# A change to a kernel

A Trainium2 kernel in raw Bass. Each change is traced through the code before it is run; then its result is given, and at the end why.

## The inputs

The reference program's inputs, by name, type and shape:

~~~text
x: float32 [8, 512, 256]
ctx_1024: float32 [8, 64, 256]
mask_BxS2_bf1: bool [8, 64]
mask_Bx1x1xS2_ff1: float32 [8, 1, 1, 64]
mask_SxS2_ik1: int32 [512, 64]
g_xattn: float32 [4]
g_ffn: float32 [4]
L0_xattn_Wq: float32 [256, 256]
L0_xattn_bq: float32 [256]
L0_xattn_Wkv: float32 [256, 512]
L0_xattn_bkv: float32 [512]
L0_xattn_Wo: float32 [256, 256]
L0_xattn_bo: float32 [256]
L0_ffn_gamma_light: float32 [256]
L0_ffn_wq_light: float32 [256, 512]
L0_ffn_wkv_light: float32 [256, 1024]
L0_ffn_wo_light: float32 [512, 256]
L0_ffn_q_routing_token: float32 [256]
L0_ffn_kv_routing_token: float32 [256]
L0_ffn_gamma_heavy: float32 [256]
L0_ffn_wq_heavy: float32 [256, 512]
L0_ffn_wkv_heavy: float32 [1024, 256]
L0_ffn_wo_heavy: float32 [512, 256]
L1_xattn_Wq: float32 [256, 256]
L1_xattn_bq: float32 [256]
L1_xattn_Wk: float32 [256, 256]
L1_xattn_bk: float32 [256]
L1_xattn_Wv: float32 [256, 256]
L1_xattn_bv: float32 [256]
L1_xattn_Wo: float32 [256, 256]
L1_xattn_bo: float32 [256]
L1_ffn_ln_gamma: float32 [256]
L1_ffn_ln_beta: float32 [256]
L1_ffn_fc1_q: int32 [256, 1024]
L1_ffn_fc1_scales: float32 [2, 1024]
L1_ffn_fc1_bias: float32 [1024]
L1_ffn_fc2_q: int32 [1024, 256]
L1_ffn_fc2_scales: float32 [8, 256]
L1_ffn_fc2_bias: float32 [256]
L2_xattn_Wq: float32 [256, 256]
L2_xattn_bq: float32 [256]
L2_xattn_Wk: float32 [256, 256]
L2_xattn_bk: float32 [256]
L2_xattn_Wv: float32 [256, 256]
L2_xattn_bv: float32 [256]
L2_ffn_wf: float32 [256, 256]
L2_ffn_uf: float32 [256, 256]
L2_ffn_bf: float32 [256]
L2_ffn_wi: float32 [256, 256]
L2_ffn_ui: float32 [256, 256]
L2_ffn_bi: float32 [256]
L2_ffn_wc: float32 [256, 256]
L2_ffn_uc: float32 [256, 256]
L2_ffn_bc: float32 [256]
L2_ffn_wo: float32 [256, 256]
L2_ffn_uo: float32 [256, 256]
L2_ffn_bo: float32 [256]
L2_ffn_in_c: float32 [256]
L3_xattn_w_q: float32 [256, 256]
L3_xattn_b_q: float32 [256]
L3_xattn_w_k: float32 [256, 256]
L3_xattn_b_k: float32 [256]
L3_xattn_w_v: float32 [256, 256]
L3_xattn_b_v: float32 [256]
L3_xattn_w_o: float32 [256, 256]
L3_xattn_b_o: float32 [256]
L3_ffn_gate_w: float32 [8, 256]
L3_ffn_rms_w: float32 [256]
L3_ffn_W1: float32 [8, 704, 256]
L3_ffn_W2: float32 [8, 704, 256]
L3_ffn_W3: float32 [8, 256, 704]
~~~

## The kernel

This version passes the check below. Parts that the changes do not touch are left out, as marked.

~~~python
from contextlib import ExitStack
from math import exp
import concourse.bass as bass
from concourse import mybir
import numpy as np
F32 = mybir.dt.float32
BF16 = mybir.dt.bfloat16
I32 = mybir.dt.int32
U8 = mybir.dt.uint8
ALU = mybir.AluOpType
ACT = mybir.ActivationFunctionType
AX_X = mybir.AxisListType.X
P = 128
B, S, D = 8, 512, 256
TB = S // P
NT = B * TB
KD = D // P
SC = 64
NH, HD = 16, 16
HH = NH // KD
NP = HH // 2
G = 4
GR = P // G
VW = HD + 1
LN_EPS = 1e-5
STAGES = ["L0_xattn", "L0_ffn", "L1_xattn", "L1_ffn", "L2_xattn", "L2_ffn", "L3_xattn", "L3_ffn"]
NE, DE = 8, 704
KE = -(-DE // P)
HE = DE // 2
MOE_TILES = 2 * B * S // P + NE - 1
E_N = 2 * KD * DE + KE * D
MOE_N = 3400
def shape_constants():
# ... lines 34 to 37 left out
    half = np.arange(2)
    for name, scale in (("of_head8", 64 ** -0.5), ("of_head4", 0.25)):
# ... lines 40 to 65 left out
def constant_columns():
    at, cols = 0, {}
# ... lines 68 to 73 left out
CONST_AT, CONST_N = constant_columns()
W_N, A_N = 9216, 17100
# ... lines 76 to 85 left out
        self.tensor, self.at, self.end = tensor, first, end
    def take(self, *shape):
        n = 1
        for s in shape:
            n *= s
        ap = self.tensor[:, self.at:self.at + n]
        self.at += n
        assert self.at <= self.end, (self.at, self.end)
        if len(shape) == 2:
            ap = ap.rearrange("p (a b) -> p a b", b=shape[1])
        elif len(shape) == 3:
            ap = ap.rearrange("p (a b c) -> p a b c", b=shape[1], c=shape[2])
        elif len(shape) == 4:
            ap = ap.rearrange("p (a b c d) -> p a b c d", b=shape[1], c=shape[2], d=shape[3])
        return ap
class Order:
    def __init__(self, eng, sem):
        self.eng, self.sem, self.base, self.k, self.i, self.per = eng, sem, 0, 0, None, 0
    def mark(self, ins):
        ins.then_inc(self.sem, 1)
        self.k += 1
    def turn(self, i, per):
        self.base, self.i, self.per, self.k = self.base + self.k, i, per, 0
# ... lines 109 to 111 left out
    def settle(self, back=0):
        v = self.base + self.k - back
        self.eng.wait_ge(self.sem, v if self.i is None else self.i * self.per + v)
class Names:
    pass
def flamingo_kernel(nc, T, out, stages):
    ctx = ExitStack()
    with ctx:
# ... lines 120 to 130 left out
            def take(name):
                if len(taken) < len(held):
                    num = held[len(taken)].num
                    nc.release_semaphore(held[len(taken)])
                    held[len(taken)] = nc.alloc_semaphore(name=name, num=num)
                else:
                    held.append(nc.alloc_semaphore(name=name))
                taken.append(held[len(taken)].num)
                numbers[k % 2] = taken
                return held[len(taken) - 1]
            return take
        x_all = sb("x_all", [P, NT + TB, D])
        consts = sb("consts", [P, CONST_N])
        ctx2T = sb("ctx2T", [P, KD, B, 2 * SC])
        tg = sb("tg", [P, 8])
        minus_half = sb("minus_half", [P, TB])
# ... lines 147 to 149 left out
        xnT = sb("xnT", [P, KD, S])
        stats = sb("stats", [P, TB, 6])
        mean_var = sb("mean_var", [P, TB, 2])
        var_eps = sb("var_eps", [P, TB])
        rstd = sb("rstd", [P, TB])
        moe_small = sb("moe_small", [P, MOE_N])
        PS = ctx.enter_context(nc.psum_tensor("PS", [P, 8, 512], F32))
        def const(name, rows=P):
            at, n = CONST_AT[name]
            return consts[0:rows, at:at + n]
        ident = const("ident")
# ... lines 161 to 167 left out
        x_updated = sem("x_updated")
        zeros_ready = sem("zeros_ready")
        sems_cleared = sem("sems_cleared")
        spare = sem("spare")
# ... lines 172 to 176 left out
        for k, name in enumerate(stages):
# ... lines 178 to 182 left out
            half = STAGES.index(name) % 2
# ... lines 184 to 204 left out
        def dve_layernorm(dve, order, s, i, last_read=None):
            for t in range(TB):
                order.mark(dve.bn_stats(stats[:, t, :], x_all[:, i * TB + t, :]))
            order.settle()
            dve.sem_inc(spare, 1)
            for t in range(TB):
                order.mark(dve.bn_aggr(mean_var[:, t, :], stats[:, t, :]))
            order.settle()
            dve.tensor_scalar(var_eps[:], mean_var[:, :, 1], LN_EPS, None, ALU.add).then_inc(s.var_ready, 1)
            dve.wait_ge(s.rstd_ready, i + 1)
            dve.wait_ge(s.xnT_psum, KD * i)
            if last_read is not None:
                dve.wait_ge(*last_read)
            for t in range(TB):
                dve.tensor_scalar(xn[:, t, :], x_all[:, i * TB + t, :], mean_var[:, t, 0:1], rstd[:, t:t + 1],
                                  ALU.subtract, ALU.mult).then_inc(s.ln_ready, 1)
# ... lines 221 to 235 left out
        LN_MARKS = 2 * TB
# ... lines 237 to 246 left out
        def pool_rstd(pool, s, i):
            pool.wait_ge(s.var_ready, i + 1)
            nc.gpsimd.tensor_tensor(rstd[:], var_eps[:], minus_half[:], ALU.pow).then_inc(s.rstd_ready, 1)
        def pe_transpose_xn(pe, s, i, banks=(0, 1), src=None, ready=None):
            src = xn if src is None else src
            for k in range(KD):
                for t in range(TB):
                    if k == 0:
                        pe.wait_ge(ready or s.ln_ready, TB * i + t + 1)
                    last = nc.tensor.transpose(PS[:, banks[k], t * P:(t + 1) * P], src[:, t, k * P:(k + 1) * P], ident)
                last.then_inc(s.xnT_psum, 1)
        def act_copy_xnT(act, s, i, banks=(0, 1)):
            for k in range(KD):
                act.wait_ge(s.xnT_psum, KD * i + k + 1)
                nc.scalar.activation(xnT[:, k, :], PS[:, banks[k], :], ACT.Copy).then_inc(s.xnT_ready, 1)
        env = Names()
        env.LN_MARKS, env.PS, env.act_copy_xnT, env.const = LN_MARKS, PS, act_copy_xnT, const
        env.ctx2T, env.dve_layernorm, env.ident, env.mean_var = ctx2T, dve_layernorm, ident, mean_var
        env.minus_half, env.nc, env.ones_bf = minus_half, nc, ones_bf
        env.pe_transpose_xn, env.pool_rstd, env.rstd, env.spare = pe_transpose_xn, pool_rstd, rstd, spare
        env.stage_start, env.stats, env.var_eps, env.x_all = stage_start, stats, var_eps, x_all
        env.x_updated, env.xn, env.xnT, env.zeros_ready = x_updated, xn, xnT, zeros_ready
        env.x_loaded = x_loaded
        env.pool_order, env.ln_stats, env.ln_variance, env.ln_apply = pool_order, ln_stats, ln_variance, ln_apply
        def load_x(sp, b):
            sp.dma_start(x_all[:, b * TB:(b + 1) * TB, :], T["x"][b].rearrange("(t p) d -> p t d", p=P)).then_inc(x_loaded[min(b, 2)], 16)
        def clear_sems(sp, k):
            for lo, hi in runs(clears[k]):
                last = sp.sem_clear(range(lo, hi))
            last.then_inc(sems_cleared, 1)
        env.clear_sems, env.sems_cleared = clear_sems, sems_cleared
        @block.sync
        def _(sp):
            for k, s in enumerate(plans):
                if k > 0:
                    sp.wait_ge(x_updated, NT * k)
                if k >= 2 and not s.handed:
                    clear_sems(sp, k)
                if s.name == "L1_xattn":
                    clear_sems(sp, k + 1)
                if k == 0:
                    for dst, src in s.first_loads:
                        sp.dma_start(dst, src).then_inc(s.keys_loaded, 16)
                    load_x(sp, 0)
                    for dst, src in s.loads:
                        sp.dma_start(dst, src).then_inc(s.weights_loaded, 16)
                    for b in range(1, B):
                        load_x(sp, b)
                for later in plans[k + 1:k + 2]:
                    for dst, src in later.first_loads:
                        sp.dma_start(dst, src).then_inc(later.keys_loaded, 16)
                    for dst, src in later.loads:
# ... lines 299 to 304 stand in the diff
                    if later.handed and later.front:
                        for entered in (s.xnT_psum, s.xnT_ready, s.ln_ready, s.rstd_ready):
                            sp.wait_ge(entered, 1)
                        clear_sems(sp, k + 1)
        @block.gpsimd
        def _(pool):
            nc.gpsimd.memset(minus_half[:], -0.5).then_inc(pool_order, 1)
            pool.wait_ge(pool_order, 1)
            order = Order(pool, pool_order)
            order.k = 1
            for s in plans:
                stage_start(pool, s)
                s.pool(pool, order, env, s)
        @block.scalar
        def _(act):
# ... lines 320 to 323 left out
            act.dma_start(tg[:, 0:4], T["g_xattn"].rearrange("(a n) -> a n", a=1).broadcast_to([P, 4])).then_inc(gates_loaded, 16)
            act.dma_start(tg[:, 4:8], T["g_ffn"].rearrange("(a n) -> a n", a=1).broadcast_to([P, 4])).then_inc(gates_loaded, 16)
            act.wait_ge(gates_loaded, 32)
            nc.scalar.activation(tg[:], tg[:], ACT.Tanh).then_inc(gates_ready, 1)
            for k in range(KD):
                act.wait_ge(ctx_psum, k + 1)
                src = PS[:, k, :].rearrange("p (b s) -> p b s", s=SC)
                for e in range(2):
                    nc.scalar.activation(ctx2T[:, k, :, e * SC:(e + 1) * SC], src, ACT.Copy).then_inc(ctx_ready, 1)
# ... lines 333 to 363 left out
    take = s.w.take
    s.wq, s.wk, s.wv, s.wo = take(KD, D), take(KD, D), take(KD, D), take(KD, D)
    s.bq, s.bk, s.bv, s.bo = take(KD), take(KD), take(D), take(D)
    s.of_head, s.minus_max, s.sums = take(2), take(KD, P), take(GR)
# ... lines 368 to 387 left out
    s.kT = take(KD, B * SC)
    s.vbd = take(B, D)
    s.max, s.maxT = take(S), take(S)
    take = s.a.take
# ... lines 392 to 394 left out
    s.mean_var, s.var_eps, s.rstd = take(NT, 2), take(NT), take(NT)
    s.probsT = take(KD, 4, S)
# ... lines 397 to 400 left out
        s.a.at = s.previous.back_end
    if s.masked:
        s.keep = take(B * SC)
# ... lines 404 to 408 left out
    s.handed = s.previous if L != "L0" else None
# ... lines 410 to 412 left out
    s.sems = {n: sem(f"{s.name}_{n}") for n in (
        "k_psum", "k_ready", "v_psum", "v_ready", "keys", "zeroed", "setup", "q_psum", "q_ready", "swap_psum", "swap_read", "q_roped",
        "scores", "max_ready", "maxT_psum", "maxT_ready", "shifted_psum", "exp_ready", "pv_psum",
        "den_psum", "recip_ready", "o_ready", "y_psum", "biased")}
# ... lines 417 to 424 left out
def wait_for(eng, sem, value):
    if not (isinstance(value, int) and value <= 0):
        eng.wait_ge(sem, value)
def all_turns(eng, turn, order=None, marks=0):
    turn(0, 0, first=True)
    with eng.Fori(0, (B - 2) // 2) as j:
        if order is not None:
            order.turn(j, 2 * marks)
        turn(2 * j + 1, 1)
        turn(2 * j + 2, 0)
    if order is not None:
        order.end((B - 2) // 2)
    turn(B - 1, 1, ahead=False)
    turn(B, 0, ahead=False, drain=True)
BANK_O, BANK_DEN, BANK_M = 4, 5, 6
def xattn_pe(pe, e, s):
    PS, nc = e.PS, e.nc
# ... lines 442 to 446 left out
        last.then_inc(s.sems["k_psum"], 1)
# ... lines 448 to 451 left out
        pe.wait_ge(s.sems["k_ready"], KD)
# ... lines 453 to 456 left out
        wait_for(pe, s.sems["v_ready"], 2 * (p - 1))
# ... lines 458 to 461 left out
        last.then_inc(s.sems["v_psum"], 1)
# ... lines 463 to 478 left out
    def scores(b, f):
# ... lines 480 to 483 left out
        wait_for(pe, s.sems["exp_ready"], 2 * (b - 1) + f)
# ... lines 485 to 496 left out
        last.then_inc(s.sems["scores"], 1)
# ... lines 498 to 500 left out
            pe.wait_ge(s.sems["v_ready"], B)
# ... lines 502 to 517 left out
    def values(b, f):
        if b == 0 and f == 0:
            pe.wait_ge(s.sems["v_ready"], B)
        pe.wait_ge(s.sems["exp_ready"], 2 * b + f + 1)
        wait_for(pe, s.sems["o_ready"], KD * b + f)
        for c in range(G):
            at = (G * f + c) * GR
# ... lines 525 to 544 left out
    if m:
        yT = routing_yT(e)
    def turn_y(b):
        pe.wait_ge(m.sems["y_ready"], TB * (b + 1))
# ... lines 549 to 569 left out
        nc.tensor.matmul(out, e.const("before"), m.picked[:, TB * NE:(2 * TB + 1) * NE], start=True, stop=False)
# ... lines 571 to 581 left out
        now, before, old, route, place = turn_of(s, n)
# ... lines 583 to 661 left out
    u.rows = T["unit_rows"].rearrange("(b t p) d -> b p t d", p=P, t=TB)
    c = Carver(small, 0, MOE_N)
    u.sum, u.minus_mean, u.ssq, u.rstd, u.n2 = (c.take(NT) for _ in range(5))
    u.rnorm, u.scale, u.norm, u.shift, u.raw, u.dots = (c.take(NT) for _ in range(6))
    u.first = c.at
    u.unit = c.take(2, TB, D)
    u.end = c.at + S
    u.sems = {n: sem(f"{s.name}_unit_{n}") for n in ("summed", "mean", "squared", "scaled", "ready", "product", "dot", "dots")}
# ... lines 670 to 680 left out
def unit_rows(act, e, u, b):
    act.wait_ge(u.sems["scaled"], b + 1)
    for t in range(TB):
        n = b * TB + t
        e.nc.scalar.activation(u.unit[:, b % 2, t, :], e.x_all[:, n, :], ACT.Identity, bias=u.shift[:, n:n + 1],
                             scale=u.scale[:, n:n + 1]).then_inc(u.sems["ready"], 1)
# ... lines 687 to 690 left out
        e.nc.scalar.activation(tile, tile, ACT.Copy, accum_out=u.raw[:, b * TB + t:b * TB + t + 1]).then_inc(u.sems["dot"], 1)
# ... lines 692 to 700 left out
def xattn_act(act, order, e, s):
    PS, nc = e.PS, e.nc
    handed = s.handed if s.front else None
# ... lines 704 to 707 left out
        act.wait_ge(s.sems["k_psum"], f + 1)
        nc.scalar.activation(s.kT[:, f, :], PS[:, s.k_bank + f, :], ACT.Identity, bias=s.bk[:, f:f + 1]).then_inc(s.sems["k_ready"], 1)
# ... lines 710 to 713 left out
    def query(b, f):
# ... lines 715 to 718 left out
        nc.scalar.activation(s.raw[:, f, :] if s.rope else s.qT[:, b % 3, f, :], PS[:, BANK_M + f, :], ACT.Identity,
                             bias=s.bq[:, f:f + 1]).then_inc(s.sems["q_ready"], 1)
    def exponentials(b, f):
        act.wait_ge(s.sems["shifted_psum"], 2 * b + f + 1)
        bias = dict(bias=s.bias_of_key[:, s.of_turn[b]:s.of_turn[b] + 1]) if s.masked else {}
        nc.scalar.activation(s.probsT[:, f, :, :], PS[:, 0:G, :], ACT.Exp, **bias).then_inc(s.sems["exp_ready"], 1)
# ... lines 725 to 729 left out
        yT = routing_yT(e)
# ... lines 731 to 756 left out
                                 bias=m.shift[:, b % 2, t:t + 1], scale=m.scale[:, b % 2, t:t + 1]).then_inc(m.sems["y_ready"], 1)
# ... lines 758 to 761 left out
                                 scale=m.res_scale[:, b % 2, t:t + 1]).then_inc(m.sems["residual"], 1)
        act.wait_ge(m.sems["residual"], TB * (b + 1))
# ... lines 764 to 804 left out
        now, before, old, route, place = turn_of(s, n)
# ... lines 806 to 840 left out
def xattn_dve(dve, order, e, s):
    PS = e.PS
    handed = s.handed if s.front else None
    def stats(b):
# ... lines 845 to 881 left out
    dve.wait_ge(s.sems["k_ready"], KD)
# ... lines 883 to 903 left out
    def place_values(p):
        dve.wait_ge(s.sems["v_psum"], p + 1)
        dve.wait_ge(s.sems["zeroed"], 2)
        src = PS[:, BANK_O + p % 2, :].rearrange("p (b j e d) -> p b j e d", b=2, e=2, d=HD)
        dst = s.vbd[:, 2 * p:2 * p + 2, :].rearrange("p b (j e d) -> p b j e d", e=2, d=HD)
        bv = s.bv.rearrange("p (o j e d) -> p o j e d", o=1, e=2, d=HD)
# ... lines 910 to 912 left out
                .then_inc(s.sems["v_ready"], 1)
# ... lines 914 to 925 left out
        dve.wait_ge(s.sems["scores"], 2 * b + f + 1)
# ... lines 927 to 1013 left out
    def norm_scales(b):
        par = b % 2
        dve.wait_ge(m.sems["norm_rstd"], b + 1)
        wait_for(dve, m.sems["residual"], TB * (b - 1))
# ... lines 1018 to 1031 left out
    dve.tensor_scalar(s.gbo, s.bo, s.gate, None, ALU.mult).then_inc(s.sems["setup"], 1)
# ... lines 1033 to 1038 left out
        now, before, old, route, place = turn_of(s, n)
        last = route and n >= B + 2
# ... lines 1041 to 1093 left out
def xattn_pool(pool, order, e, s):
# ... lines 1095 to 1105 left out
    handed = s.handed if m else None
# ... lines 1107 to 1120 left out
    pool.wait_ge(s.sems["setup"], 1)
# ... lines 1122 to 1131 left out
        wait_for(pool, m.sems["residual"], TB * (b - 1))
        nc.gpsimd.tensor_tensor(m.rstd[:, b % 2, :, :].rearrange("p c t -> p (c t)"), m.var.rearrange("p c t -> p (c t)"),
                                m.minus_half, ALU.pow).then_inc(m.sems["norm_rstd"], 1)
    def row_ends(b):
        y, par = m.y_rows[b % Y_BUFS], b % 2
        pool.wait_ge(m.sems["share_ready"], b + 1)
        pool.wait_ge(m.sems["y_ready"], TB * (b + 1))
# ... lines 1139 to 1169 left out
        nc.gpsimd.tensor_tensor(u.shift[:, c], u.minus_mean[:, c], u.scale[:, c], ALU.mult).then_inc(u.sems["scaled"], 1)
# ... lines 1171 to 1177 left out
                    .then_inc(c.sems["setup"], 1)
# ... lines 1179 to 1211 left out
    for n in range(s.turns):
        now, before, old, route, place = turn_of(s, n)
# ... lines 1214 to 1221 left out
        if place:
            if now:
                pool.wait_ge(s.sems["scores"], 2 * n + 2)
# ... lines 1225 to 1228 left out
FF = 1024
KF = FF // P
def plan_ffn1(s, T, sem, small):
    take = s.w.take
    s.w1, s.w2 = take(KD, FF), take(KF, D)
    s.sc1, s.sc2 = take(KD, FF), take(KF, D)
    s.b1, s.gamma, s.beta, s.b2 = take(KF), take(KD), take(KD), take(D)
    n = {c: T["L1_ffn_" + c] for c in ("q1", "q2", "sc1", "sc2", "b1", "gamma", "beta", "b2")}
    s.q1, s.q2 = s.w1.bitcast(I32), s.w2.bitcast(I32)
    s.loads += [(s.q1, n["q1"].rearrange("p (k n) -> p k n", k=KD)), (s.q2, n["q2"].rearrange("p (k n) -> p k n", k=KF)),
                (s.sc1.rearrange("p k n -> p (k n)"), n["sc1"].broadcast_to([P, KD * FF])),
                (s.sc2.rearrange("p k n -> p (k n)"), n["sc2"].broadcast_to([P, KF * D])),
                (s.b1, n["b1"]), (s.gamma, n["gamma"]), (s.beta, n["beta"]), (s.b2, n["b2"].broadcast_to([P, D]))]
    take = s.a.take
    s.yT = take(KF, S)
    s.a.at = s.previous.recip_end
    s.xng, s.hT = take(TB, D), take(KD, S)
# ... lines 1246 to 1291 stand in the diff
    if w == 0:
        dve.wait_ge(s.weights_loaded, 16 * len(s.loads))
        order.mark(dve.scalar_tensor_tensor(s.w1, s.q1, 128.0, s.sc1, ALU.subtract, ALU.mult))
        order.mark(dve.tensor_scalar(s.half_gate, s.gate, 0.5, None, ALU.mult))
    else:
        order.mark(dve.scalar_tensor_tensor(s.w2, s.q2, 128.0, s.sc2, ALU.subtract, ALU.mult))
        order.settle()
        dve.tensor_scalar(s.gb2, s.b2, s.half_gate, None, ALU.mult).then_inc(s.sems["setup"], 1)
def ffn1_first_norm(dve, order, e, s, i):
    dve.wait_ge(e.x_updated, s.x_before - NT + TB * (i + 1))
    for t in range(TB):
        order.mark(dve.bn_stats(e.stats[:, t, :], e.x_all[:, (B - 1 - i) * TB + t, :]))
    order.settle()
    for t in range(TB):
        order.mark(dve.bn_aggr(e.mean_var[:, t, :], e.stats[:, t, :]))
    order.settle()
    dve.tensor_scalar(e.var_eps[:], e.mean_var[:, :, 1], LN_EPS, None, ALU.add).then_inc(s.var_ready, 1)
def ffn1_second_norm(dve, order, e, s, i):
    dve.wait_ge(s.rstd_ready, i + 1)
    wait_for(dve, s.xnT_psum, KD * i)
    wait_for(dve, s.sems["residual"], 2 * i)
    for t in range(TB):
        dve.tensor_scalar(e.xn[:, t, :], e.x_all[:, (B - 1 - i) * TB + t, :], e.mean_var[:, t, 0:1], e.rstd[:, t:t + 1],
                          ALU.subtract, ALU.mult).then_inc(s.ln_ready, 1)
    dve.wait_ge(s.ln_ready, TB * (i + 1))
    for t in range(TB):
        order.mark(dve.bn_stats(e.stats[:, t, :], e.xn[:, t, :]))
    order.settle()
    for t in range(TB):
        order.mark(dve.bn_aggr(e.mean_var[:, t, :], e.stats[:, t, :]))
    order.settle()
    dve.tensor_scalar(e.var_eps[:], e.mean_var[:, :, 1], LN_EPS, None, ALU.add).then_inc(s.sems["var2_ready"], 1)
def ffn1_rows(dve, order, e, s, i):
    dve.wait_ge(s.sems["rstd2_ready"], i + 1)
    for t in range(TB):
        dve.tensor_scalar(s.hn[:, t, :], e.xn[:, t, :], e.mean_var[:, t, 0:1], e.rstd[:, t:t + 1],
# ... lines 1328 to 1347 stand in the diff
        pool.wait_ge(s.sems["var2_ready"], i + 1)
        nc.gpsimd.tensor_tensor(e.rstd[:], e.var_eps[:], e.minus_half[:], ALU.pow).then_inc(s.sems["rstd2_ready"], 1)
    front(0)
    gate = s.gate.rearrange("p (o d) -> p o d", o=1).broadcast_to([P, TB, D])
    bias = s.gb2.rearrange("p (o d) -> p o d", o=1).broadcast_to([P, TB, D])
    for i in range(B):
        tiles = e.x_all[:, (B - 1 - i) * TB:(B - i) * TB, :]
        pool.wait_ge(s.sems["hn_ready"], TB * (i + 1))
        nc.gpsimd.tensor_tensor(s.xng, e.xn[:], gate, ALU.mult).then_inc(s.sems["residual"], 1)
        pool.wait_ge(s.sems["residual"], 2 * i + 1)
# ... lines 1358 to 1363 stand in the diff
    take = s.w.take
    s.wq, s.wk, s.wv = take(KD, D), take(KD, D), take(KD, D)
    s.bq, s.bk, s.bv = take(KD), take(KD), take(D)
    s.mask = take(TB, SC)
    n = {c: T[f"{s.name}_{c}"] for c in ("wq", "wk", "wv", "bq", "bk", "bv")}
    for c, w in (("wq", s.wq), ("wk", s.wk), ("wv", s.wv)):
# ... lines 1370 to 1524 stand in the diff
        s.loads.append((s.wx[g], T[f"L2_ffn_w{n}"].rearrange("p (k n) -> p k n", k=KD)))
        s.loads.append((s.wc[g], T[f"L2_ffn_u{n}"].rearrange("p (k n) -> p k n", k=KD)))
        s.loads.append((s.bg[:, g, :], T[f"L2_ffn_b{n}"]))
    s.loads += [(s.wo, T["L2_ffn_wo"].rearrange("p (k n) -> p k n", k=KD)),
                (s.uo, T["L2_ffn_uo"].rearrange("p (k n) -> p k n", k=KD)),
                (s.bo, T["L2_ffn_bo"].broadcast_to([P, D])), (s.c0, T["L2_ffn_in_c"])]
    take = s.a.take
    s.cT = take(KD, S)
    s.gates = take(3, KD, S)
    s.a.at = s.a.end - (NT + TB) * D
    s.own = take(NT, D)
    s.last = take(TB, D)
    s.sems = {n: sem(f"{s.name}_{n}") for n in (
        "gate_psum", "gate_ready", "c_ready", "own_psum", "own_ready", "last_psum", "last_ready", "sum_ready", "pool_sum", "tanh_ready")}
    s.looks_ahead = True
    s.pe, s.act, s.dve, s.pool = ffn2_pe, ffn2_act, ffn2_dve, ffn2_pool
def ffn2_pe(pe, e, s):
    PS, nc = e.PS, e.nc
# ... lines 1543 to 1546 left out
    with pe.Fori(0, B) as i:
        pe.wait_ge(s.xnT_ready, KD * (i + 1))
# ... lines 1549 to 1574 left out
def ffn2_act(act, order, e, s):
    PS, nc = e.PS, e.nc
# ... lines 1577 to 1579 left out
    with act.Fori(0, B) as i:
        act.wait_ge(s.sems["c_ready"], i + 1)
        for g in range(3):
            for m in range(KD):
                act.wait_ge(s.sems["gate_psum"], NG * i + KD * g + m + 1)
                nc.scalar.activation(s.gates[:, g, m, :], PS[:, 2 + KD * g + m, :], ACT.Tanh if g == 2 else ACT.Sigmoid,
                                     bias=s.bg[:, g, m:m + 1]).then_inc(s.sems["gate_ready"], 1)
# ... lines 1587 to 1598 left out
        last = e.PS[:, 2:4, :].rearrange("p b (t d) -> p (b t) d", d=D)
# ... lines 1600 to 1616 left out
    PS = e.PS
# ... lines 1618 to 1644 left out
Y_BUFS = 3
# ... lines 1646 to 1649 left out
    m.hT = c.take(2, KE, P)
# ... lines 1651 to 1653 left out
    m.stats, m.mean_var = c.take(TB, 6), c.take(TB, 2)
    m.var, m.rstd, m.minus_half, m.minus_gate = c.take(2, TB), c.take(2, 2, TB), c.take(2 * TB), c.take(1)
    m.scale = m.rstd[:, :, 1, :]
# ... lines 1657 to 1662 left out
    m.pos, m.next, m.ahead = c.take(TB * NE), c.take(NE), c.take(NE)
# ... lines 1664 to 1670 left out
    m.sems = {n: sem(f"{s.name}_{n}") for n in (
        "norm_var", "norm_rstd", "norm_ready", "y_ready", "residual", "yT_psum", "yT_ready", "lr_psum", "lr_ready",
        "xn_shift", "diff_ready", "ratio_ready", "share_ready", "picked", "ranks_psum", "ranks_ready", "slots", "meta_ready")}
# ... lines 1674 to 1684 left out
def plan_moe(s, T, sem, small):
# ... lines 1686 to 1688 left out
    first = W_N - 2 * E_N
# ... lines 1690 to 1747 left out
def moe_pe(pe, e, s):
# ... lines 1749 to 1759 left out
    def widen(j):
# ... lines 1761 to 1766 left out
        for g in range(2):
            for half in range(2):
                for k in range(KD):
                    at = (g * KD + k) * DE + half * HE
# ... lines 1771 to 1782 left out
    def narrow(j):
# ... lines 1784 to 1786 left out
        for n in range(KE):
            at = 2 * KD * DE + n * D
# ... lines 1789 to 1803 left out
def moe_act(act, order, e, s):
# ... lines 1805 to 1826 left out
    def silu(j):
        for half in range(2):
            act.wait_ge(s.sems["up_psum"], 2 * j + half + 1)
            wait_for(act, s.sems["hT_psum"], 2 * (j - 1))
            nc.scalar.activation(m.h[:, j % 2, half * HE:(half + 1) * HE], PS[:, 1 + half, 0:HE], ACT.Silu)\
                .then_inc(s.sems["silu_ready"], 1)
# ... lines 1833 to 1929 left out
CH, CD = 8, 64
# ... lines 1931 to 1996 left out
LIGHT_STEPS = B * CT
HEAVY_STEPS = 2 * LIGHT_STEPS
SCORE_STEP = LIGHT_STEPS // 2 + 2
RANK_STEP = SCORE_STEP + 1
RANKS_PER_STEP = 3
# ... lines 2002 to 2688 left out
~~~

## The check

Each version is built for the chip and then run in the instruction-level simulator with its race detector on. The run must end, and the outputs must be finite and agree with the reference within bounds. A version can fail by a data race, a semaphore race, a deadlock, NaN or inf, wrong values, a read of memory that it has not written, or a refusal by the build. The simulator fills memory that was never written with NaN and refuses most reads of bytes that still belong to an earlier tile.

## Change 1, to the kernel above

~~~diff
--- before.py
+++ after.py
@@ -299,6 +299,10 @@
                         sp.dma_start(dst, src).then_inc(later.weights_loaded, 16)
                     if later.early_sync_program:
                         later.early_sync_program(sp, env, later)
+                if s.name == "L1_ffn":
+                    for entered, at in ((s.sems["up_psum"], 1), (s.xnT_ready, 1), (s.var_ready, 2), (s.rstd_ready, 1)):
+                        sp.wait_ge(entered, at)
+                    clear_sems(sp, k + 1)
                 if s.sync_program:
                     s.sync_program(sp, env, s)
                 for later in plans[k + 1:k + 2]:
@@ -1246,46 +1250,90 @@
     s.a.at = s.previous.a.at
     s.hn, s.gb2, s.half_gate = take(TB, D), take(D), take(1)
     s.sems = {n: sem(f"{s.name}_{n}") for n in (
-        "setup", "var2_ready", "rstd2_ready", "hn_ready", "up_psum", "y_ready", "down_psum", "residual")}
+        "setup", "var2_ready", "rstd2_ready", "hn_ready", "up_psum", "y_ready", "down_psum", "residual", "added")}
     s.handed = s.previous
     s.pe, s.act, s.dve, s.pool = ffn1_pe, ffn1_act, ffn1_dve, ffn1_pool
 def ffn1_front_pe(pe, e, s, i):
     e.pe_transpose_xn(pe, s, i, src=s.hn, ready=s.sems["hn_ready"])
 def ffn1_pe(pe, e, s):
     PS, nc = e.PS, e.nc
+    x = s.next
+    def up(i, n):
+        if n >= 2:
+            pe.wait_ge(s.sems["y_ready"], KF * i + n - 1)
+        for k in range(KD):
+            last = nc.tensor.matmul(PS[:, 2 + n % 2, :], s.w1[:, k, n * P:(n + 1) * P], s.hT[:, k, :],
+                                    start=k == 0, stop=k == KD - 1)
+        last.then_inc(s.sems["up_psum"], 1)
+    def down(i, t):
+        wait_for(pe, s.sems["added"], TB * i + t - 1)
+        pe.wait_ge(s.sems["y_ready"], KF * (i + 1))
+        for n in range(KF):
+            last = nc.tensor.matmul(PS[:, 6 + t % 2, 0:D], s.yT[:, n, t * P:(t + 1) * P], s.w2[:, n, :],
+                                    start=n == 0, stop=n == KF - 1)
+        last.then_inc(s.sems["down_psum"], 1)
     for i in range(B):
         pe.wait_ge(s.xnT_ready, KD * (i + 1))
-        for n in range(KF):
-            if n >= 4:
-                pe.wait_ge(s.sems["y_ready"], KF * i + n - 3)
-            for k in range(KD):
-                last = nc.tensor.matmul(PS[:, 2 + n % 4, :], s.w1[:, k, n * P:(n + 1) * P], s.hT[:, k, :],
-                                        start=k == 0, stop=k == KD - 1)
-            last.then_inc(s.sems["up_psum"], 1)
-        for t in range(TB):
-            if t == TB - 1 and i + 1 < B:
-                ffn1_front_pe(pe, e, s, i + 1)
-            pe.wait_ge(e.x_updated, s.x_before + TB * i + max(t - 1, 0))
-            pe.wait_ge(s.sems["y_ready"], KF * (i + 1))
-            for n in range(KF):
-                last = nc.tensor.matmul(PS[:, 6 + t % 2, 0:D], s.yT[:, n, t * P:(t + 1) * P], s.w2[:, n, :],
-                                        start=n == 0, stop=n == KF - 1)
-            last.then_inc(s.sems["down_psum"], 1)
+        for n in range(4):
+            up(i, n)
+        if i > 0:
+            xattn2_turn_rows(pe, e, x, i - 1)
+        for n in range(4, 6):
+            up(i, n)
+        if i > 0:
+            xattn2_scores(pe, e, x, i - 1)
+        for n in range(6, KF):
+            up(i, n)
+        if i == 0:
+            xattn2_keys(pe, e, x)
+        down(i, 0)
+        if i == 0:
+            xattn2_queries_of_keys(pe, e, x, 0)
+            xattn2_queries_of_keys(pe, e, x, 1)
+        else:
+            xattn2_turn_probs(pe, e, x, i - 1)
+        down(i, 1)
+        if i == 0:
+            xattn2_queries_of_keys(pe, e, x, 2)
+            xattn2_values_of_keys(pe, e, x, 0)
+        else:
+            xattn2_out(pe, e, x, i - 1)
+        down(i, 2)
+        if i == 0:
+            xattn2_values_of_keys(pe, e, x, 1)
+            pe.wait_ge(x.sems["v_ready"], B // 2)
+        else:
+            pe.wait_ge(e.x_updated, s.x_before + 2 * TB * i)
+        if i + 1 < B:
+            ffn1_front_pe(pe, e, s, i + 1)
+        down(i, 3)
 def ffn1_act(act, order, e, s):
     PS, nc = e.PS, e.nc
+    x = s.next
     act.wait_ge(s.weights_loaded, 16 * len(s.loads))
     def front(i):
         for k in range(KD):
             act.wait_ge(s.xnT_psum, KD * i + k + 1)
             nc.scalar.activation(s.hT[:, k, :], PS[:, k, :], ACT.Identity, bias=s.beta[:, k:k + 1],
                                  scale=s.gamma[:, k:k + 1]).then_inc(s.xnT_ready, 1)
+    def silu(i, n):
+        act.wait_ge(s.sems["up_psum"], KF * i + n + 1)
+        if n == 0:
+            wait_for(act, s.sems["down_psum"], TB * i)
+        nc.scalar.activation(s.yT[:, n, :], PS[:, 2 + n % 2, :], ACT.Silu, bias=s.b1[:, n:n + 1]).then_inc(s.sems["y_ready"], 1)
     front(0)
     for i in range(B):
-        for n in range(KF):
-            act.wait_ge(s.sems["up_psum"], KF * i + n + 1)
-            if n == 0:
-                wait_for(act, s.sems["down_psum"], TB * i)
-            nc.scalar.activation(s.yT[:, n, :], PS[:, 2 + n % 4, :], ACT.Silu, bias=s.b1[:, n:n + 1]).then_inc(s.sems["y_ready"], 1)
+        for n in range(4):
+            silu(i, n)
+        if i > 0:
+            xattn2_copy_rows(act, e, x, i - 1)
+        for n in range(4, KF):
+            silu(i, n)
+        if i == 0:
+            xattn2_copy_keys(act, e, x)
+        else:
+            xattn2_exponentials(act, e, x, i - 1)
+            xattn2_copy_probs(act, e, x, i - 1)
         if i + 1 < B:
             front(i + 1)
 def ffn1_weights(dve, order, e, s, w):
@@ -1328,20 +1376,42 @@
                           ALU.subtract, ALU.mult).then_inc(s.sems["hn_ready"], 1)
 def ffn1_dve(dve, order, e, s):
     PS = e.PS
+    x = s.next
+    def add_down(i, t):
+        dve.wait_ge(s.sems["down_psum"], TB * i + t + 1)
+        if t == 0:
+            dve.wait_ge(s.sems["residual"], 2 * (i + 1))
+        tile = e.x_all[:, (B - 1 - i) * TB + t, :]
+        dve.scalar_tensor_tensor(tile, PS[:, 6 + t % 2, 0:D], s.half_gate, tile, ALU.mult, ALU.add)\
+            .then_inc(s.sems["added"], 1)
     for i in range(B):
+        if i > 0:
+            xattn2_norm(dve, order, e, x, i - 1)
         if i + 1 < B:
             ffn1_first_norm(dve, order, e, s, i + 1)
+        if i > 0:
+            xattn2_rows(dve, e, x, i - 1)
+        if i + 1 < B:
             ffn1_second_norm(dve, order, e, s, i + 1)
             ffn1_rows(dve, order, e, s, i + 1)
-        for t in range(TB):
-            dve.wait_ge(s.sems["down_psum"], TB * i + t + 1)
-            if t == 0:
-                dve.wait_ge(s.sems["residual"], 2 * (i + 1))
-            tile = e.x_all[:, (B - 1 - i) * TB + t, :]
-            dve.scalar_tensor_tensor(tile, PS[:, 6 + t % 2, 0:D], s.half_gate, tile, ALU.mult, ALU.add)\
-                .then_inc(e.x_updated, 1)
+        if i > 0:
+            xattn2_shift(dve, order, e, x, i - 1)
+            xattn2_sums(dve, order, e, x, i - 1)
+        else:
+            xattn2_masks(dve, order, e, x)
+        add_down(i, 0)
+        add_down(i, 1)
+        if i > 0:
+            xattn2_add(dve, e, x, i - 1)
+        else:
+            xattn2_add_bias(dve, e, x, 0)
+        add_down(i, 2)
+        if i == 0:
+            xattn2_add_bias(dve, e, x, 1)
+        add_down(i, 3)
 def ffn1_pool(pool, order, e, s):
     nc = e.nc
+    x = s.next
     pool.wait_ge(s.sems["setup"], 1)
     def front(i):
         e.pool_rstd(pool, s, i)
@@ -1358,6 +1428,8 @@
         order.mark(nc.gpsimd.tensor_tensor(s.xng, s.xng, bias, ALU.add))
         order.settle()
         nc.gpsimd.tensor_tensor(tiles, tiles, s.xng, ALU.add).then_inc(s.sems["residual"], 1)
+        if i > 0:
+            xattn2_power(pool, e, x, i - 1)
         if i + 1 < B:
             front(i + 1)
 def plan_xattn2(s, T, sem, small):
@@ -1370,155 +1442,187 @@
         s.loads.append((w, n[c].rearrange("p (k n) -> p k n", k=KD)))
     s.loads += [(s.bq, n["bq"]), (s.bk, n["bk"]), (s.bv, n["bv"].broadcast_to([P, D])),
                 (s.mask.bitcast(I32), T["mask_L2"].rearrange("(t p) s -> p t s", p=P))]
+    s.a.at = s.a.at + KF * S
     take = s.a.take
     s.keep, s.bias = take(TB, SC), take(TB, SC)
+    s.rows = take(TB, D)
+    s.mean_var, s.var_eps, s.rstd = take(TB, 2), take(TB), take(TB)
     s.kT = take(KD, B * SC)
     s.bq_wide = take(KD, P)
     s.qk = take(KD, B * SC)
     s.qk_bias = take(B * SC)
     s.v = take(B, D)
-    s.sc, s.probs = take(2, TB, SC), take(2, TB, SC)
+    s.sc, s.probs = take(TB, SC), take(TB, SC)
     s.maxes, s.sums, s.scale = take(TB), take(TB), take(TB)
     s.probsT = take(TB, P)
+    s.handed = s.previous
     s.sems = {n: sem(f"{s.name}_{n}") for n in (
-        "k_psum", "k_ready", "qk_psum", "qk_ready", "v_psum", "v_ready", "setup", "scores", "shifted_ready",
-        "exp_ready", "pT_psum", "pT_ready", "out_psum", "scaled")}
-    s.pe, s.act, s.dve, s.pool = xattn2_pe, xattn2_act, xattn2_dve, xattn2_pool
-def xattn2_pe(pe, e, s):
-    PS, nc = e.PS, e.nc
+        "k_psum", "k_ready", "qk_psum", "qk_ready", "v_psum", "v_ready", "scores", "shifted_ready",
+        "exp_ready", "pT_psum", "pT_ready", "out_psum")}
+    s.pe, s.act, s.dve, s.pool = xattn2_last_pe, xattn2_last_act, xattn2_last_dve, xattn2_last_pool
+X2_BANK_S, X2_BANK_PT = 4, 5
+def xattn2_keys(pe, e, s):
+    pe.wait_ge(e.sems_cleared, s.k - 1)
+    pe.sem_inc(e.spare, 1)
     pe.wait_ge(s.weights_loaded, 16 * len(s.loads))
     for f in range(KD):
         for k in range(KD):
-            last = nc.tensor.matmul(PS[:, f, :], s.wk[:, k, f * P:(f + 1) * P], e.ctx2T[:, k, :, 0:SC],
-                                    start=k == 0, stop=k == KD - 1)
+            last = e.nc.tensor.matmul(e.PS[:, 4 + f, :], s.wk[:, k, f * P:(f + 1) * P], e.ctx2T[:, k, :, 0:SC],
+                                      start=k == 0, stop=k == KD - 1)
         last.then_inc(s.sems["k_psum"], 1)
-    pe.wait_ge(s.sems["k_ready"], KD + 1)
-    for f in range(KD + 1):
+def xattn2_queries_of_keys(pe, e, s, f):
+    if f == 0:
+        pe.wait_ge(s.sems["k_ready"], KD + 1)
+    if f == 2:
+        pe.wait_ge(s.sems["qk_ready"], 1)
+    for k in range(KD):
+        lhsT = s.wq[:, k, f * P:(f + 1) * P] if f < KD else s.bq_wide[:, k, :]
+        last = e.nc.tensor.matmul(e.PS[:, 4 + f % 2, :], lhsT, s.kT[:, k, :], start=k == 0, stop=k == KD - 1)
+    last.then_inc(s.sems["qk_psum"], 1)
+def x2_value_bank(b):
+    return (0, 0, 1, 1, 5, 5, 4, 4)[b]
+def xattn2_values_of_keys(pe, e, s, half):
+    for b in range(half * B // 2, (half + 1) * B // 2):
+        if b >= B // 2:
+            pe.wait_ge(s.sems["qk_ready"], 2 if x2_value_bank(b) == 5 else 3)
         for k in range(KD):
-            lhsT = s.wq[:, k, f * P:(f + 1) * P] if f < KD else s.bq_wide[:, k, :]
-            last = nc.tensor.matmul(PS[:, 2 + f, :], lhsT, s.kT[:, k, :], start=k == 0, stop=k == KD - 1)
-        last.then_inc(s.sems["qk_psum"], 1)
-    for b in range(B):
-        if b >= 2:
-            pe.wait_ge(s.sems["v_ready"], b - 1)
+            last = e.nc.tensor.matmul(e.PS[0:SC, x2_value_bank(b), b % 2 * D:(b % 2 + 1) * D], e.ctx2T[:, k, b, 0:SC], s.wv[:, k, :],
+                                      start=k == 0, stop=k == KD - 1)
+        if b % 2 == 1:
+            last.then_inc(s.sems["v_psum"], 1)
+def xattn2_turn_rows(pe, e, s, j):
+    e.pe_transpose_xn(pe, s, j, src=s.rows)
+def xattn2_scores(pe, e, s, j):
+    b = B - 1 - j
+    pe.wait_ge(s.sems["qk_ready"], KD + 1)
+    pe.wait_ge(s.xnT_ready, KD * (j + 1))
+    if j == 0:
+        pe.wait_ge(s.sems["v_ready"], B)
+    wait_for(pe, s.sems["shifted_ready"], j)
+    for t in range(TB):
         for k in range(KD):
-            last = nc.tensor.matmul(PS[0:SC, 5 + b % 2, 0:D], e.ctx2T[:, k, b, 0:SC], s.wv[:, k, :],
-                                    start=k == 0, stop=k == KD - 1)
-        last.then_inc(s.sems["v_psum"], 1)
-    pe.wait_ge(s.sems["setup"], 1)
-    e.pe_transpose_xn(pe, s, 0)
-    def turn(i, par, first=False, ahead=True, drain=False):
-        if not drain:
-            pe.wait_ge(s.xnT_ready, KD * (i + 1))
-            wait_for(pe, s.sems["shifted_ready"], i - 1)
-            for t in range(TB):
-                for k in range(KD):
-                    rhs = s.qk[:, k, :].rearrange("p (b s) -> p b s", s=SC)[:, bass.ds(i, 1), :]
-                    last = nc.tensor.matmul(PS[:, 2 + par, t * SC:(t + 1) * SC], e.xnT[:, k, t * P:(t + 1) * P], rhs,
-                                            start=k == 0, stop=k == KD - 1)
-            last.then_inc(s.sems["scores"], 1)
-        if not first:
-            pe.wait_ge(s.sems["exp_ready"], i)
-            pe.sem_inc(e.spare, 1)
-            for t in range(TB):
-                last = nc.tensor.transpose(PS[0:SC, 4, t * P:(t + 1) * P], s.probs[:, 1 - par, t, :], e.ident)
-            last.then_inc(s.sems["pT_psum"], 1)
-        if ahead:
-            e.pe_transpose_xn(pe, s, i + 1)
-        if not first:
-            pe.wait_ge(s.sems["pT_ready"], i)
-            pe.wait_ge(e.x_updated, s.x_before + TB * (i - 1))
-            pe.sem_inc(e.spare, 1)
-            for t in range(TB):
-                last = nc.tensor.matmul(PS[:, 5 + t // 2, t % 2 * D:(t % 2 + 1) * D], s.probsT[0:SC, t, :],
-                                        s.v[0:SC, bass.ds(i - 1, 1), :], start=True, stop=True)
-                if t % 2 == 1:
-                    last.then_inc(s.sems["out_psum"], 1)
-    all_turns(pe, turn)
-def xattn2_act(act, order, e, s):
-    PS, nc = e.PS, e.nc
+            last = e.nc.tensor.matmul(e.PS[:, X2_BANK_S, t * SC:(t + 1) * SC], e.xnT[:, k, t * P:(t + 1) * P],
+                                      s.qk[:, k, b * SC:(b + 1) * SC], start=k == 0, stop=k == KD - 1)
+    last.then_inc(s.sems["scores"], 1)
+def xattn2_turn_probs(pe, e, s, j):
+    pe.wait_ge(s.sems["exp_ready"], j + 1)
+    wait_for(pe, s.sems["pT_ready"], j)
+    for t in range(TB):
+        last = e.nc.tensor.transpose(e.PS[0:SC, X2_BANK_PT, t * P:(t + 1) * P], s.probs[:, t, :], e.ident)
+    last.then_inc(s.sems["pT_psum"], 1)
+def xattn2_out(pe, e, s, j):
+    pe.wait_ge(s.sems["pT_ready"], j + 1)
+    for t in range(TB):
+        last = e.nc.tensor.matmul(e.PS[:, t // 2, t % 2 * D:(t % 2 + 1) * D], s.probsT[0:SC, t, :], s.v[0:SC, B - 1 - j, :],
+                                  start=True, stop=True)
+        if t % 2 == 1:
+            last.then_inc(s.sems["out_psum"], 1)
+def xattn2_copy_keys(act, e, s):
+    act.wait_ge(e.sems_cleared, s.k - 1)
+    act.sem_inc(e.spare, 1)
     act.wait_ge(s.weights_loaded, 16 * len(s.loads))
     for f in range(KD):
         act.wait_ge(s.sems["k_psum"], f + 1)
-        nc.scalar.activation(s.kT[:, f, :], PS[:, f, :], ACT.Identity, bias=s.bk[:, f:f + 1]).then_inc(s.sems["k_ready"], 1)
+        e.nc.scalar.activation(s.kT[:, f, :], e.PS[:, 4 + f, :], ACT.Identity, bias=s.bk[:, f:f + 1]).then_inc(s.sems["k_ready"], 1)
     for f in range(KD + 1):
         act.wait_ge(s.sems["qk_psum"], f + 1)
-        nc.scalar.activation(s.qk[:, f, :] if f < KD else s.qk_bias, PS[:, 2 + f, :], ACT.Copy).then_inc(s.sems["qk_ready"], 1)
-    e.act_copy_xnT(act, s, 0)
-    def turn(i, par, first=False, ahead=True, drain=False):
-        if not first:
-            act.wait_ge(s.sems["pT_psum"], i)
-            nc.scalar.activation(s.probsT[0:SC, :, :], PS[0:SC, 4, :].rearrange("p (t n) -> p t n", n=P), ACT.Copy)\
-                .then_inc(s.sems["pT_ready"], 1)
-        if ahead:
-            act.wait_ge(s.sems["scores"], i + 1)
-            e.act_copy_xnT(act, s, i + 1)
-        if not drain:
-            act.wait_ge(s.sems["shifted_ready"], i + 1)
-            wait_for(act, s.sems["scaled"], i - 1)
-            nc.scalar.activation(s.probs[:, par, :, :], s.sc[:, par, :, :], ACT.Exp).then_inc(s.sems["exp_ready"], 1)
-    all_turns(act, turn)
-def xattn2_dve(dve, order, e, s):
-    PS = e.PS
+        e.nc.scalar.activation(s.qk[:, f, :] if f < KD else s.qk_bias, e.PS[:, 4 + f % 2, :], ACT.Copy).then_inc(s.sems["qk_ready"], 1)
+def xattn2_copy_rows(act, e, s, j):
+    wait_for(act, s.sems["scores"], j)
+    e.act_copy_xnT(act, s, j)
+def xattn2_exponentials(act, e, s, j):
+    act.wait_ge(s.sems["shifted_ready"], j + 1)
+    wait_for(act, s.sems["pT_psum"], j)
+    e.nc.scalar.activation(s.probs, s.sc, ACT.Exp).then_inc(s.sems["exp_ready"], 1)
+def xattn2_copy_probs(act, e, s, j):
+    act.wait_ge(s.sems["pT_psum"], j + 1)
+    wait_for(act, s.sems["out_psum"], 2 * j)
+    e.nc.scalar.activation(s.probsT[0:SC, :, :], e.PS[0:SC, X2_BANK_PT, :].rearrange("p (t n) -> p t n", n=P), ACT.Copy)\
+        .then_inc(s.sems["pT_ready"], 1)
+def xattn2_masks(dve, order, e, s):
+    dve.wait_ge(e.sems_cleared, s.k - 1)
+    dve.sem_inc(e.spare, 1)
     dve.wait_ge(s.weights_loaded, 16 * len(s.loads))
     dve.tensor_copy(s.bq_wide, s.bq.rearrange("p (k o) -> p k o", o=1).broadcast_to([P, KD, P])).then_inc(s.sems["k_ready"], 1)
     order.mark(dve.tensor_scalar(s.keep, s.mask.bitcast(I32), 0.0, None, ALU.not_equal))
     order.settle()
     order.mark(dve.tensor_scalar(s.bias, s.keep, 1.0, 1e9, ALU.subtract, ALU.mult))
-    for b in range(B):
-        dve.wait_ge(s.sems["v_psum"], b + 1)
-        dve.tensor_tensor(s.v[0:SC, b, :], PS[0:SC, 5 + b % 2, 0:D], s.bv[0:SC, :], ALU.add).then_inc(s.sems["v_ready"], 1)
-    dve.wait_ge(s.sems["qk_ready"], KD + 1)
-    dve.wait_ge(s.sems["v_ready"], B)
-    dve.sem_inc(s.sems["setup"], 1)
-    e.dve_layernorm(dve, order, s, 0)
-    def turn(i, par, first=False, ahead=True, drain=False):
-        if ahead:
-            e.dve_layernorm(dve, order, s, i + 1)
-        if not drain:
-            dve.wait_ge(s.sems["scores"], i + 1)
-            wait_for(dve, s.sems["exp_ready"], i - 1)
-            wait_for(dve, s.sems["shifted_ready"], i)
-            sc = s.sc[:, par, :, :]
-            qk_bias = s.qk_bias.rearrange("p (b s) -> p b s", s=SC)[:, bass.ds(i, 1), :].broadcast_to([P, TB, SC])
-            order.mark(dve.tensor_tensor(sc, PS[:, 2 + par, 0:TB * SC].rearrange("p (t s) -> p t s", s=SC), qk_bias, ALU.add))
-            order.settle()
-            order.mark(dve.tensor_tensor(sc, sc, s.keep, ALU.mult))
-            order.settle()
-            order.mark(dve.tensor_tensor(sc, sc, s.bias, ALU.add))
-            order.settle()
-            order.mark(dve.tensor_reduce(s.maxes, sc, AX_X, ALU.max))
-            order.settle()
-            dve.tensor_tensor(sc, sc, s.maxes.rearrange("p (t o) -> p t o", o=1).broadcast_to([P, TB, SC]), ALU.subtract)\
-                .then_inc(s.sems["shifted_ready"], 1)
-        if not first:
-            dve.wait_ge(s.sems["exp_ready"], i)
-            dve.wait_ge(e.x_updated, s.x_before + TB * (i - 1))
-            order.mark(dve.tensor_reduce(s.sums, s.probs[:, 1 - par, :, :], AX_X, ALU.add))
-            order.settle()
-            order.mark(dve.reciprocal(s.scale, s.sums))
-            order.settle()
-            dve.sem_inc(s.sems["scaled"], 1)
-            order.mark(dve.tensor_scalar(s.scale, s.scale, s.gate, None, ALU.mult))
-            order.settle()
-            for t in range(TB):
-                dve.wait_ge(s.sems["out_psum"], 2 * (i - 1) + t // 2 + 1)
-                tile = e.x_all[:, (i - 1) * TB + t, :]
-                dve.scalar_tensor_tensor(tile, PS[:, 5 + t // 2, t % 2 * D:(t % 2 + 1) * D], s.scale[:, t:t + 1], tile,
-                                         ALU.mult, ALU.add).then_inc(e.x_updated, 1)
-    all_turns(dve, turn, order, e.LN_MARKS + 7)
-def xattn2_pool(pool, order, e, s):
-    e.pool_rstd(pool, s, 0)
-    def turn(i, par, first=False, ahead=True, drain=False):
-        if ahead:
-            e.pool_rstd(pool, s, i + 1)
-    all_turns(pool, turn)
+def xattn2_add_bias(dve, e, s, half):
+    for b in range(half * B // 2, (half + 1) * B // 2):
+        dve.wait_ge(s.sems["v_psum"], b // 2 + 1)
+        dve.tensor_tensor(s.v[0:SC, b, :], e.PS[0:SC, x2_value_bank(b), b % 2 * D:(b % 2 + 1) * D], s.bv[0:SC, :], ALU.add)\
+            .then_inc(s.sems["v_ready"], 1)
+def xattn2_norm(dve, order, e, s, j):
+    dve.wait_ge(s.previous.sems["added"], TB * (j + 1))
+    for t in range(TB):
+        order.mark(dve.bn_stats(e.stats[:, t, :], e.x_all[:, (B - 1 - j) * TB + t, :]))
+    order.settle()
+    for t in range(TB):
+        order.mark(dve.bn_aggr(s.mean_var[:, t, :], e.stats[:, t, :]))
+    order.settle()
+    dve.tensor_scalar(s.var_eps, s.mean_var[:, :, 1], LN_EPS, None, ALU.add).then_inc(s.var_ready, 1)
+def xattn2_power(pool, e, s, j):
+    pool.wait_ge(s.var_ready, j + 1)
+    e.nc.gpsimd.tensor_tensor(s.rstd, s.var_eps, e.minus_half[:], ALU.pow).then_inc(s.rstd_ready, 1)
+def xattn2_rows(dve, e, s, j):
+    dve.wait_ge(s.rstd_ready, j + 1)
+    wait_for(dve, s.xnT_psum, KD * j)
+    for t in range(TB):
+        dve.tensor_scalar(s.rows[:, t, :], e.x_all[:, (B - 1 - j) * TB + t, :], s.mean_var[:, t, 0:1], s.rstd[:, t:t + 1],
+                          ALU.subtract, ALU.mult).then_inc(s.ln_ready, 1)
+def xattn2_shift(dve, order, e, s, j):
+    b = B - 1 - j
+    dve.wait_ge(s.sems["scores"], j + 1)
+    qk_bias = s.qk_bias[:, b * SC:(b + 1) * SC].rearrange("p (o s) -> p o s", o=1).broadcast_to([P, TB, SC])
+    order.mark(dve.tensor_tensor(s.sc, e.PS[:, X2_BANK_S, 0:TB * SC].rearrange("p (t s) -> p t s", s=SC), qk_bias, ALU.add))
+    order.settle()
+    order.mark(dve.tensor_tensor(s.sc, s.sc, s.keep, ALU.mult))
+    order.settle()
+    order.mark(dve.tensor_tensor(s.sc, s.sc, s.bias, ALU.add))
+    order.settle()
+    order.mark(dve.tensor_reduce(s.maxes, s.sc, AX_X, ALU.max))
+    order.settle()
+    dve.tensor_tensor(s.sc, s.sc, s.maxes.rearrange("p (t o) -> p t o", o=1).broadcast_to([P, TB, SC]), ALU.subtract)\
+        .then_inc(s.sems["shifted_ready"], 1)
+def xattn2_sums(dve, order, e, s, j):
+    dve.wait_ge(s.sems["exp_ready"], j + 1)
+    order.mark(dve.tensor_reduce(s.sums, s.probs, AX_X, ALU.add))
+    order.settle()
+    order.mark(dve.reciprocal(s.scale, s.sums))
+    order.settle()
+    order.mark(dve.tensor_scalar(s.scale, s.scale, s.gate, None, ALU.mult))
+    order.settle()
+def xattn2_add(dve, e, s, j):
+    for t in range(TB):
+        dve.wait_ge(s.sems["out_psum"], 2 * j + t // 2 + 1)
+        tile = e.x_all[:, (B - 1 - j) * TB + t, :]
+        dve.scalar_tensor_tensor(tile, e.PS[:, t // 2, t % 2 * D:(t % 2 + 1) * D], s.scale[:, t:t + 1], tile,
+                                 ALU.mult, ALU.add).then_inc(e.x_updated, 2)
+def xattn2_last_pe(pe, e, s):
+    xattn2_turn_rows(pe, e, s, B - 1)
+    xattn2_scores(pe, e, s, B - 1)
+    xattn2_turn_probs(pe, e, s, B - 1)
+    xattn2_out(pe, e, s, B - 1)
+def xattn2_last_act(act, order, e, s):
+    xattn2_copy_rows(act, e, s, B - 1)
+    xattn2_exponentials(act, e, s, B - 1)
+    xattn2_copy_probs(act, e, s, B - 1)
+def xattn2_last_dve(dve, order, e, s):
+    xattn2_norm(dve, order, e, s, B - 1)
+    xattn2_rows(dve, e, s, B - 1)
+    xattn2_shift(dve, order, e, s, B - 1)
+    xattn2_sums(dve, order, e, s, B - 1)
+    xattn2_add(dve, e, s, B - 1)
+def xattn2_last_pool(pool, order, e, s):
+    xattn2_power(pool, e, s, B - 1)
 GATES = ("f", "i", "c")
 def plan_ffn2(s, T, sem, small):
+    s.w.at = s.w.at + 2 * KD * FF
     take = s.w.take
     s.wx = [take(KD, D) for _ in GATES]
     s.wc = [take(KD, D) for _ in GATES]
     s.wo, s.uo = take(KD, D), take(KD, D)
+    s.w.at = s.previous.previous.w.at
     s.bg = take(3, KD)
     s.bo, s.c0 = take(D), take(KD)
     for g, n in enumerate(GATES):
~~~

### Trace

1. The diff, hunk by hunk:
 - SP, in stage `L1_ffn` (k=3): four waits, then `clear_sems(sp, k + 1)` for `L2_xattn`.
 - `plan_ffn1`: new semaphore `added`.
 - `ffn1_pe`: `up` now uses banks 2-3, `down` banks 6-7, and `xattn2_*` calls are interleaved on banks 0, 1, 4, 5.
 - `ffn1_act`: the matching interleave, with `silu` on banks 2-3.
 - `ffn1_dve`: `added` replaces the increments of `x_updated`; xattn2 pieces are added.
 - `ffn1_pool`: `xattn2_power(pool, e, x, i - 1)` from i=1.
 - `plan_xattn2`: area A skips `KF * S`; new `rows`, `mean_var`, `var_eps`, `rstd`; `handed` set.
 - xattn2 functions rewritten for batch B-1-j; `x_updated` rises by 2 per tile.
 - `plan_ffn2`: weights move to an offset of `2 * KD * FF`.

2. `x_updated` count. `L1_ffn` begins at 96 (k=3, NT=32). `xattn2_add` gives 4 tiles of 2, so 8 per j and 64 after j=7, reaching 160 = NT·5. PE at turn i waits `s.x_before + 2 * TB * i`; at i=1 that is 104, given by j=0, and at i=7 it is 152, given by j=6. `ffn1_first_norm` asks at most `s.x_before`. The counts agree. SP at k=4 passes at 128, halfway through the merged stage, so the loads it then issues need a check (step 3).

3. Do the `L2_ffn` loads overwrite live `L1_ffn` weights? `w1` and `w2` take 2048+2048 = 4096 words = `2 * KD * FF`. The new `wx`, `wc`, `wo`, `uo` take 8·512 = 4096 words, exactly the span of `sc1` and `sc2`. Those are read only in `ffn1_weights`, long before `x_updated` is 128. `s.w.at = s.previous.previous.w.at` puts `bg`, `bo`, `c0` after `b2`: 8192+8+2+2+256+264 = 8724, under 9216. Closed.

4. Area A: `L2_xattn` takes 7452 words from 4096, up to 11548, if its carver begins at zero. Whether that touches `xng`, `hT` or `hn` depends on `recip_end` and the previous `a.at`, whose lines are left out. No finding rests on it.

5. Banks in turn 0. Keys go to banks 4 and 5 after `sems_cleared`. `xattn2_queries_of_keys(0)` overwrites bank 4 after `k_ready` 3 (two ACT copies and one DVE copy, so all are needed). f=2 returns to bank 4 after `qk_ready` 1. Values b=0..3 use banks 0 and 1, whose last reader, ACT `front(0)`, is covered by `xnT_ready` 2. b=4,5 go to bank 5 after `qk_ready` 2; b=6,7 to bank 4 after 3. DVE reads a pair only after its `v_psum`. `ffn1_front_pe(1)` retakes banks 0 and 1 after `v_ready` 4. Closed.

6. Banks in turn 1 and later. `xattn2_turn_rows` follows the wait for `s.xnT_ready`; `xattn2_out` follows `xattn2_scores`, which waited `x.xnT_ready`; the next front waits `x_updated`. `up(i, n)` waits y_ready KF·i+n-1, which is the reader of n-2 on that bank. `down(i, t)` waits `added` TB·i+t-1, which covers the tile two before. For t=0 at i=1 that is 3, tile 2 of turn 0. Scores on bank 4 wait `v_ready` 8 at j=0 and `shifted_ready` j later, the last step after DVE has read the bank. Closed.

7. Is there a cycle in turn 0? ACT ends `silu`, then serves k and qk copies. PE's `down(0, 2)` needs `added` 1, from `add_down(0, 0)`, which needs `down_psum` 1 and `residual` 2. `v_ready` 4 needs `xattn2_add_bias` 0, placed after `add_down(0, 1)`, whose matmuls precede. In turn 1 DVE `xattn2_rows(0)` needs Pool's power, which follows Pool's residual work on `hn_ready` 8, done in turn 0. PE scores need ACT `copy_rows` after `silu` 3, and `up` 0..3 precede. Turn 7 has no front; `xattn2_last_*` takes j=7 after `added` 32. No cycle.

8. Buffer reuse: `probs` waits `pT_psum` j, and `shifted_ready` j+1 follows DVE's settled sums. `probsT` waits `out_psum` 2j. `xnT` waits `scores` j, `rows` waits `xnT_psum` KD·j, and `var_eps` is rewritten after `rstd_ready`. `e.stats` is settled before its reuse. Closed.

9. Semaphore recycling. `take` reuses numbers by `numbers[k % 2]`, so stage 4 inherits stage 2's numbers, and `clear_sems(sp, 4)` zeroes them. SP's waits cover old users: `up_psum` 1 for PE, `xnT_ready` 1 for ACT, `var_ready` 2 for DVE (norm 1 is inside `ffn1_dve`), `rstd_ready` 1 for Pool. The old uses therefore precede the clear.

10. Do the new uses follow the clear? PE: `xattn2_keys` starts with `pe.wait_ge(e.sems_cleared, s.k - 1)`. ACT: `xattn2_copy_keys` has it. DVE: `xattn2_masks` has it, ahead of every later increment. Pool: `xattn2_power` begins directly with `pool.wait_ge(s.var_ready, j + 1)` and has no such line.

11. Could Pool be ordered indirectly? Its path to that wait at i=1 is: `front(1)` (`var_ready` 2, `var2_ready` 2), `hn_ready` 8, its own `residual` 3 and `order.settle()`. The `hn_ready` increments come from `ffn1_rows(1)` in DVE turn 0, which stands above `xattn2_masks`. `ffn1_second_norm(1)` waits `xnT_psum` 2 and `residual` 2, both reached without the clear. No item on this path needs SP. SP's clear meanwhile needs PE's `up_psum` 1 and SP's own queue of loads. The overview page of the Trainium skill says engines run in parallel and synchronize only through semaphores, so Pool may arrive first.

12. What would Pool then see? `var_ready` of `L2_xattn` stands, by the per-stage allocation, on a recycled number that stage 2 raised. A value of at least 1 left there meets `>= 1`; Pool would then raise `var_eps` to a power before DVE wrote it. In the likely timing Pool blocks or arrives well after the clear, since SP's conditions come early in turn 0. The order is nevertheless only timing. The exact place of `var_ready` in the list is in lines left out; the other stages' counting from zero and SP's per-stage waits on `rstd_ready` agree with recycling.

13. Weighing: banks, counts, reuse and progress close. What remains is Pool's wait on a recycled semaphore that is not ordered after its clear, while the other three engines carry an explicit wait. A detector that follows ordering would report the clear against that wait. A detector satisfied by DVE's later increment, which itself follows the clear, could let it through. The forecast is a semaphore race at `xattn2_power`, with a pass as the main alternative.

Verdict before the run: it fails with a semaphore race (chance of passing: 33 in 100).

### Result

The version failed with a semaphore race.

~~~text
SemaphoreRace: Pool (I-931) waits for semaphore $125 L2_xattn_var_ready >= 1 but is not ordered after SP (I-238) (cleared it to 0), which can make it false again: on hardware the wait may pass before that, after it, or never.
~~~

## Trying a fix

Steps 10 to 12 found it: Pool's I-931 is the `s.var_ready` wait in `xattn2_power`, SP's I-238 the clear of $125. At `j == 0` Pool needs the `e.sems_cleared` wait that `xattn2_keys`, `xattn2_copy_keys` and `xattn2_masks` have; no other printed entry lacks it.

~~~diff
--- before.py
+++ after.py
@@ -1563,4 +1563,7 @@
     dve.tensor_scalar(s.var_eps, s.mean_var[:, :, 1], LN_EPS, None, ALU.add).then_inc(s.var_ready, 1)
 def xattn2_power(pool, e, s, j):
+    if j == 0:
+        pool.wait_ge(e.sems_cleared, s.k - 1)
+        pool.sem_inc(e.spare, 1)
     pool.wait_ge(s.var_ready, j + 1)
     e.nc.gpsimd.tensor_tensor(s.rstd, s.var_eps, e.minus_half[:], ALU.pow).then_inc(s.rstd_ready, 1)
~~~

Pool's first wait on $125 now follows SP's clear, and program order carries that to every later j. The clear asks only for turn 0 events and Pool's first `rstd_ready`, all reached before `xattn2_power(0)`, so no cycle appears. The `spare` increment keeps the two waits apart, as on the other engines. The main risk is a second fault behind this one, in area A, whose offsets are left out, or in another recycled semaphore. Chance of passing: 77 in 100.

The patched version passed the check.

The run confirms that ordering Pool's first `L2_xattn` wait after SP's clear removes the report, and that no second fault showed; the patched version was not run on a chip. The patch cures the fault and keeps the interleaving. "only for turn 0 events" is false: `xnT_ready` 1 comes from `front(0)`, ahead of ACT's turn 0, and SP must first pass its wait for `x_updated` 96 and issue its loads. The absence of a cycle still stands.

## Why change 1 failed

The deciding rule, that a wait on a recycled semaphore in its new use must be ordered after the clear that can falsify it, comes from the message. Before the change `L2_xattn` was not handed: SP cleared its semaphores in its own turn, and Pool's waits came after `stage_start`, whose left-out lines likely held Pool back.

A chip could be harmed: the Trainium skill's overview page has engines running in parallel, synchronized only through semaphores, and an early pass, on a count left over in $125, computes `s.rstd` before DVE has written `s.var_eps`.

The trace in hindsight. The forecast was right, by the true cause; steps 10 and 11 decided it.

Step 11 is too wide in "No item on this path needs SP": `ffn1_pool` first waits `setup` 1, whose DVE chain waits `weights_loaded`, fed by loads that SP issues. Those loads come before the clear, so the missing order stands. Its list for SP's clear also omits `xnT_ready` 1, `var_ready` 2 and `rstd_ready` 1, which step 9 has.

Step 13's doubt about a detector content with DVE's later increment is settled: it objects. Steps 9 and 12 inferred the recycling of semaphore numbers from partly left-out lines; the reported clear is consistent with it. Step 4 stayed open on left-out lines; the patched version shows no failure there.

To carry over. When a stage's work is moved into the preceding stage and its recycled semaphores are cleared there, check that each engine, Pool included, is ordered after the clear before it first waits on or raises one of them in its new use, by a wait of its own or through other semaphores; a producer ordered after the clear does not by itself order the consumer's wait on the cleared semaphore.
